# A change to a kernel

A Trainium2 kernel in Tile for eight cores. Each change is traced through the code before it is run; then its result is given, and at the end why.

## The inputs

From the reference program:

~~~python
kernel_name = 'mk_conv_attn_hybrid_d2_conv_nhwc384_r4_77bb5d'
~~~

The reference program's inputs, by name, type and shape, before any split over the cores:

~~~text
x: bfloat16 [8, 32, 32, 96]
L0_conv_Wg: bfloat16 [96, 8]
L0_conv_bg: bfloat16 [8]
L0_conv_W1: bfloat16 [8, 96, 384]
L0_conv_b1: bfloat16 [8, 384]
L0_conv_W2: bfloat16 [8, 384, 96]
L0_conv_b2: bfloat16 [8, 96]
L1_attn_w_attn: bfloat16 [288, 96]
L1_attn_b_attn: bfloat16 [288]
L1_attn_w_proj: bfloat16 [96, 96]
L1_attn_b_proj: bfloat16 [96]
L1_ffn_gate_w: bfloat16 [96, 4]
L1_ffn_gate_b: bfloat16 [4]
L1_ffn_w1: bfloat16 [4, 96, 384]
L1_ffn_b1: bfloat16 [4, 384]
L1_ffn_w2: bfloat16 [4, 384, 96]
L1_ffn_b2: bfloat16 [4, 96]
~~~

## The kernel

This version passes the check below.

~~~python
from contextlib import nullcontext
from concourse import bass, mybir
from concourse.masks import make_identity
from concourse.libnrt import PhysicalAddress, get_dma_mask_from_physical, logical_to_physical_core_id
BF = mybir.dt.bfloat16
F32 = mybir.dt.float32
ACTF = mybir.ActivationFunctionType
ALU = mybir.AluOpType
AX = mybir.AxisListType.X
ENG = mybir.EngineType
def input_shard_spec():
    return {"x": (("core_a", "core_b", "hbm"), None, None, None)}
def kernel(tc, ins, outs):
    nc = tc.nc
    out = outs[0]
    P = 128
    D = 96
    HID = 384
    C = 8
    NE0 = 8
    NE1 = 4
    H = 6
    ins = {k: v[tuple(slice(None) for _ in v.shape)] for k, v in ins.items()}
    out = out[tuple(slice(None) for _ in out.shape)]
    with (
        tc.tile_pool(name="w", bufs=1) as wp,
        tc.tile_pool(name="work", bufs=2) as work,
        tc.tile_pool(name="hbuf", bufs=6) as hp,
        tc.tile_pool(name="pbig", bufs=2, space=bass.MemoryType.PSUM) as pbig,
        tc.tile_pool(name="py", bufs=3, space=bass.MemoryType.PSUM) as py,
        tc.tile_pool(name="psm", bufs=1, space=bass.MemoryType.PSUM) as psm,
        tc.manual_schedule(engines={ENG.Activation, ENG.DVE}),
    ):
        def sm(shape, dt=F32, name="sm"):
            return psm.tile(shape, dt, tag="sm", name=name)
        def yb(shape, dt=F32, name="yb"):
            return py.tile(shape, dt, tag="yb", name=name)
        def mm(o, lhsT, rhs, start=True, stop=True, **kw):
            return nc.tensor.matmul(o, lhsT, rhs, start=start, stop=stop, **kw)
        def blockmask(nblk, per, name):
            t = wp.tile([nblk * per, nblk, D], BF, name=name)
            nc.gpsimd.memset(t[:].rearrange("p a b -> p (a b)").bitcast(F32), 1.0019378662109375)
            nc.gpsimd.affine_select(
                out=t[:], in_=t[:], compare_op=ALU.is_ge, fill=0.0, base=0,
                pattern=[[-per, nblk], [0, D]], channel_multiplier=1,
            )
            nc.gpsimd.affine_select(
                out=t[:], in_=t[:], compare_op=ALU.is_ge, fill=0.0, base=per - 1,
                pattern=[[per, nblk], [0, D]], channel_multiplier=-1,
            )
            return t
        def ones_rows(t, eng):
            eng.memset(t[D : t.shape[0], :].bitcast(F32), 1.0019378662109375)
        x_tok = wp.tile([P, C, D], BF, name="x_tok")
        xf = ins["x"].rearrange("b h w d -> (b h w) d")
        nc.sync.dma_start(out=x_tok[:, 0:4, :], in_=xf[0:512].rearrange("(p c) d -> p c d", c=4))
        nc.scalar.dma_start(
            out=x_tok[:, 4:8, :].rearrange("p (a c) d -> p a c d", a=2),
            in_=xf[512:1024].rearrange("(a p c) d -> p a c d", a=2, c=2),
        )
        w1 = wp.tile([P, NE0, HID], BF, name="w1")
        w1v = ins["L0_conv_W1"].rearrange("e d f -> d e f")
        ones = wp.tile([P, 1], BF, name="ones")
        nc.vector.memset(ones[:], 1.0)
        tbl = wp.tile([P, 1], BF, name="tbl")
        mhalf = wp.tile([P, 8], F32, name="mhalf")
        nc.vector.memset(mhalf[:], -0.5)
        g3 = wp.tile([D, 32, 3], F32, name="g3")
        nc.vector.memset(g3[:], 1.0 / 3072.0)
        nc.vector.memset(w1[D:P].rearrange("p e f -> p (e f)").bitcast(F32), 0.0)
        nc.scalar.dma_start(out=w1[D : D + 1, :, :], in_=ins["L0_conv_b1"].unsqueeze(0))
        wg0 = wp.tile([D + 1, NE0], BF, name="wg0")
        nc.scalar.dma_start(out=wg0[0:D, :], in_=ins["L0_conv_Wg"][:, :])
        nc.sync.dma_start(out=w1[0:D, 0:2, :], in_=w1v[:, 0:2, :])
        nc.scalar.dma_start(out=wg0[D : D + 1, :], in_=ins["L0_conv_bg"].unsqueeze(0))
        nc.scalar.activation(tbl[:], ones[:], ACTF.Gelu)
        w2 = wp.tile([P, NE0, 3, D], BF, name="w2")
        w2v = ins["L0_conv_W2"].rearrange("e (p g) o -> p e g o", g=3)
        nc.scalar.dma_start(out=w2[:, 0:4], in_=w2v[:, 0:4])
        nc.sync.dma_start(out=w1[0:D, 2:8, :], in_=w1v[:, 2:8, :])
        nc.sync.dma_start(out=w2[:, 4:8], in_=w2v[:, 4:8])
        wat = wp.tile([D, 4, D], BF, name="wat")
        nc.sync.dma_start(out=wat[:, 0:3, :], in_=ins["L1_attn_w_attn"].rearrange("(s r) d -> r s d", s=3))
        nc.sync.dma_start(out=wat[:, 3, :], in_=ins["L1_attn_w_proj"][:, :])
        b2r = wp.tile([C * NE0, D], BF, name="b2r")
        nc.sync.dma_start(
            out=b2r[:], in_=ins["L0_conv_b2"].unsqueeze(0).to_broadcast([C, NE0, D])
        )
        waT = wp.tile([D + 1, 4, D], BF, name="waT")
        nc.sync.dma_start(out=waT[D : D + 1, 0:3, :], in_=ins["L1_attn_b_attn"].rearrange("(o s r) -> o s r", o=1, s=3))
        nc.sync.dma_start(out=waT[D : D + 1, 3, :], in_=ins["L1_attn_b_proj"].unsqueeze(0))
        wg1 = wp.tile([D + 1, NE1], BF, name="wg1")
        nc.sync.dma_start(out=wg1[0:D, :], in_=ins["L1_ffn_gate_w"][:, :])
        nc.sync.dma_start(out=wg1[D : D + 1, :], in_=ins["L1_ffn_gate_b"].unsqueeze(0))
        xnT = wp.tile([P, C * P], BF, name="xnT")
        ones_rows(xnT, nc.vector)
        x2T = wp.tile([P, C * P], BF, name="x2T")
        f1 = wp.tile([P, NE1, HID], BF, name="f1")
        nc.vector.memset(f1[D:P].rearrange("p e f -> p (e f)").bitcast(F32), 0.0)
        nc.sync.dma_start(out=f1[0:D, :, :], in_=ins["L1_ffn_w1"].rearrange("e d f -> d e f"))
        nc.sync.dma_start(out=f1[D : D + 1, :, :], in_=ins["L1_ffn_b1"].unsqueeze(0))
        f2 = wp.tile([P, NE1, 3, D], BF, name="f2")
        nc.sync.dma_start(out=f2[:], in_=ins["L1_ffn_w2"].rearrange("e (p g) o -> p e g o", g=3))
        fb2r = wp.tile([4 * NE1, D], BF, name="fb2r")
        nc.sync.dma_start(
            out=fb2r[:], in_=ins["L1_ffn_b2"].unsqueeze(0).to_broadcast([4, NE1, D])
        )
        ones_rows(x2T, nc.vector)
        ident = wp.tile([P, P], BF, name="ident")
        make_identity(nc, ident[:])
        nc.gpsimd.affine_select(
            out=g3[:], in_=g3[:], compare_op=ALU.is_ge, fill=0.0, base=0,
            pattern=[[-3, 32], [0, 3]], channel_multiplier=1,
        )
        nc.gpsimd.affine_select(
            out=g3[:], in_=g3[:], compare_op=ALU.is_ge, fill=0.0, base=2,
            pattern=[[3, 32], [0, 3]], channel_multiplier=-1,
        )
        b2blk = blockmask(C, NE0, "b2blk")
        fb2blk = blockmask(4, NE1, "fb2blk")
        warm = yb([P, 512], F32, "warm")
        for _ in range(5):
            mm(warm[:], ones[:].to_broadcast([P, P]), ones[:].to_broadcast([P, 512]))
        gram = sm([D, D + 1], F32, "gram")
        for i in range(8):
            xc = x_tok[:, i, :]
            mm(gram[:, 0:D], xc, xc, start=(i == 0), stop=(i == 7), skip_group_check=True)
            mm(gram[:, D : D + 1], xc, ones[:], start=False, stop=(i == 7), skip_group_check=True)
        xT_ps = yb([D, C * P], BF, "xT_ps")
        for i in range(8):
            nc.tensor.transpose(xT_ps[:, i * P : (i + 1) * P], x_tok[:, i, :], ident[:])
        junk = work.tile([D, D], F32, name="junk")
        st = work.tile([D, 3], F32, name="st")
        nc.vector.scalar_tensor_tensor(
            out=junk[:], in0=gram[:, 0:D], scalar=1.0, in1=ident[0:D, 0:D],
            op0=ALU.mult, op1=ALU.mult, accum_out=st[:, 1:2],
        )
        nc.vector.tensor_copy(out=st[:, 0:1], in_=gram[:, D : D + 1])
        nc.vector.tensor_scalar(out=st[:, 2:3], in0=gram[:, D : D + 1], scalar1=-1.0, scalar2=None, op0=ALU.mult)
        ones2 = wp.tile([P, 1], BF, name="ones2")
        nc.vector.tensor_copy(out=ones2[0:D], in_=st[:, 0:1])
        nc.vector.memset(ones2[:], 1.0)
        gst_ps = sm([D, 3], F32, "gst_ps")
        mm(gst_ps[:], g3[:].rearrange("p a b -> p (a b)"), st[:])
        for _ in range(4):
            mm(warm[:], ones2[:].to_broadcast([P, P]), ones2[:].to_broadcast([P, 512]))
        gst = work.tile([D, 3], F32, name="gst")
        nc.vector.tensor_copy(out=gst[:], in_=gst_ps[:])
        gvar = work.tile([D, 2], F32, name="gvar")
        nc.vector.scalar_tensor_tensor(
            out=gvar[:, 0:1], in0=gst[:, 0:1], scalar=gst[:, 2:3], in1=gst[:, 1:2],
            op0=ALU.mult, op1=ALU.add,
        )
        nc.vector.tensor_scalar(
            out=gvar[:, 0:1], in0=gvar[:, 0:1], scalar1=0.0, scalar2=1e-5, op0=ALU.max, op1=ALU.add
        )
        nc.gpsimd.tensor_tensor(out=gvar[:, 1:2], in0=gvar[:, 0:1], in1=mhalf[:D, 0:1], op=ALU.pow)
        for hf in range(2):
            hs = slice(hf * 512, hf * 512 + 512)
            nc.vector.tensor_scalar(
                out=xnT[0:D, hs], in0=xT_ps[:, hs], scalar1=gst[:, 2:3], scalar2=gvar[:, 1:2],
                op0=ALU.add, op1=ALU.mult,
            )
        nc.vector.tensor_tensor(
            out=b2blk[:], in0=b2blk[:], in1=b2r[:].unsqueeze(1).to_broadcast([C * NE0, C, D]), op=ALU.mult
        )
        xlT = wp.tile([D + 1, C * P], BF, name="xlT")
        yT = wp.tile([D + 1, C * P], BF, name="yT")
        va = wp.tile([P, C, H, 17], BF, name="va")
        wqk = wp.tile([D + 1, 2, P], BF, name="wqk")
        cbias = wp.tile([P, P], BF, name="cbias")
        kz = wp.tile([P, H, C * P], BF, name="kz")
        hmask = wp.tile([P, H], F32, name="hmask")
        nc.gpsimd.memset(hmask[:], 1.0)
        nc.gpsimd.affine_select(
            out=hmask[:], in_=hmask[:], compare_op=ALU.is_ge, fill=0.0, base=0, pattern=[[-17, H]], channel_multiplier=1,
        )
        nc.gpsimd.affine_select(
            out=hmask[:], in_=hmask[:], compare_op=ALU.is_ge, fill=0.0, base=16, pattern=[[17, H]], channel_multiplier=-1,
        )
        ones_rows(xlT, nc.gpsimd)
        nc.gpsimd.memset(va[:, :, :, 16:17], 1.0)
        nc.gpsimd.memset(wqk[:], 0.0)
        nc.gpsimd.memset(wqk[D : D + 1, 1, 0 : 17 * H].rearrange("p (h d) -> p h d", d=17)[:, :, 0:1], 1.0)
        nc.gpsimd.memset(cbias[:], 0.0)
        nc.gpsimd.affine_select(
            out=cbias[:], in_=cbias[:], compare_op=ALU.is_ge, fill=-1.0e30, base=0,
            pattern=[[1, P]], channel_multiplier=-1,
        )
        nc.gpsimd.memset(kz[:, 0:3].rearrange("p h t -> p (h t)").bitcast(F32), 0.0)
        nc.gpsimd.memset(kz[:, 3:6].rearrange("p h t -> p (h t)").bitcast(F32), 0.0)
        ones_rows(yT, nc.gpsimd)
        lgpad = {}
        for c0, n in ((0, 4), (4, 2), (6, 2)):
            lgpad[c0] = wp.tile([P, n, 8], F32, name="lgpad%d" % c0)
            nc.gpsimd.memset(lgpad[c0][:], -3.0e38)
        acc = wp.tile([P, C, D], F32, name="acc")
        o_sb = wp.tile([P, C, D], BF, name="o_sb")
        gates = {"f": wp.tile([P, C, NE1], F32, name="gf")}
        def top2(lg, nch, E, name):
            m1 = work.tile([P, nch], F32, name=name + "m1")
            nc.vector.tensor_reduce(out=m1[:], in_=lg[:], axis=AX, op=ALU.max)
            l2 = work.tile([P, nch, E], F32, name=name + "l2")
            nc.vector.tensor_tensor(
                out=l2[:], in0=lg[:], in1=m1[:].unsqueeze(2).to_broadcast([P, nch, E]), op=ALU.is_ge
            )
            nc.vector.scalar_tensor_tensor(
                out=l2[:], in0=l2[:], scalar=-3.0e38, in1=lg[:], op0=ALU.mult, op1=ALU.add
            )
            m2 = work.tile([P, nch], F32, name=name + "m2")
            nc.vector.tensor_reduce(out=m2[:], in_=l2[:], axis=AX, op=ALU.max)
            mask = work.tile([P, nch, E], F32, name=name + "mask")
            nc.vector.tensor_tensor(
                out=mask[:], in0=lg[:], in1=m2[:].unsqueeze(2).to_broadcast([P, nch, E]), op=ALU.is_ge
            )
            return m1, m2, mask
        def conv_gates():
            lp = sm([P, C, NE0], F32, "lp")
            for c in range(C):
                mm(lp[:, c, :], xnT[0 : D + 1, c * P : (c + 1) * P], wg0[:])
            lg = work.tile([P, C, NE0], F32, name="clg")
            nc.vector.tensor_copy(out=lg[:], in_=lp[:])
            m1, m2, mask = top2(lg, C, NE0, "c")
            s = work.tile([P, C], F32, name="cs")
            nc.vector.tensor_tensor(out=s[:], in0=m1[:], in1=m2[:], op=ALU.add)
            d = work.tile([P, C, NE0], F32, name="cd")
            nc.vector.scalar_tensor_tensor(
                out=d[:], in0=s[:].unsqueeze(2).to_broadcast([P, C, NE0]), scalar=-0.5, in1=lg[:],
                op0=ALU.mult, op1=ALU.add,
            )
            yield
            t = work.tile([P, C, NE0], F32, name="ct")
            nc.scalar.activation(t[:], d[:], ACTF.Tanh)
            nc.vector.tensor_scalar(out=t[:], in0=t[:], scalar1=0.5, scalar2=0.5, op0=ALU.mult, op1=ALU.add)
            g = work.tile([P, C, NE0], F32, name="cg")
            nc.vector.tensor_tensor(out=g[:], in0=t[:], in1=mask[:], op=ALU.mult)
            gates["c"] = g
        def conv_bias():
            g = gates["c"]
            gb = work.tile([P, C * NE0], BF, name="cgb")
            nc.vector.tensor_copy(out=gb[:], in_=g[:].rearrange("p c e -> p (c e)"))
            gp = sm([C * NE0, P], BF, "gp")
            nc.tensor.transpose(gp[:], gb[:], ident[:])
            gT = work.tile([C * NE0, P], BF, name="cgT")
            nc.vector.tensor_copy(out=gT[:], in_=gp[:])
            gates["bc"] = bc = wp.tile([P, C, D], F32, name="bc")
            for hf in range(2):
                hs = slice(hf * 4, hf * 4 + 4)
                ap = sm([P, 4, D], F32, "ap")
                mm(ap[:], gT[:], b2blk[:, hs, :])
                yield 1
                nc.vector.tensor_tensor(out=bc[:, hs], in0=ap[:], in1=x_tok[:, hs], op=ALU.add)
        def wprep():
            wtp = sm([D, 4, D], BF, "wtp")
            for s in range(4):
                nc.tensor.transpose(wtp[:, s, :], wat[:, s, :], ident[:D, :D])
            nc.vector.tensor_tensor(
                out=fb2blk[:], in0=fb2blk[:], in1=fb2r[:].unsqueeze(1).to_broadcast([4 * NE1, 4, D]), op=ALU.mult
            )
            nc.vector.tensor_copy(out=waT[0:D], in_=wtp[:])
            wv = waT[:, 0:2, :].rearrange("p s (h d) -> p s h d", d=16)
            wo = wqk[:, :, 0 : 17 * H].rearrange("p s (h d) -> p s h d", d=17)
            nc.vector.tensor_scalar(
                out=wo[:, 0, :, 1:17], in0=wv[:, 0], scalar1=0.25, scalar2=None, op0=ALU.mult
            )
            nc.vector.tensor_copy(out=wo[:, 1, :, 1:17], in_=wv[:, 1])
            yield 1
        SAFE = (72.0 / (97.0 * 0.25)) ** 4
        def guard():
            hd16 = wp.tile([D, H, 16], BF, name="hd16")
            nc.gpsimd.memset(hd16[:], 1.0)
            nc.gpsimd.affine_select(
                out=hd16[:], in_=hd16[:], compare_op=ALU.is_ge, fill=0.0, base=0,
                pattern=[[-16, H], [0, 16]], channel_multiplier=1,
            )
            nc.gpsimd.affine_select(
                out=hd16[:], in_=hd16[:], compare_op=ALU.is_ge, fill=0.0, base=15,
                pattern=[[16, H], [0, 16]], channel_multiplier=-1,
            )
            hsum = wp.tile([D, H], F32, name="hsum")
            nc.gpsimd.tensor_copy(out=hsum[:], in_=hd16[:, :, 0])
            yield 2
            gq = sm([D, 2, D], F32, "gq")
            for i in range(2):
                mm(gq[:, i, :], waT[:, i, :], waT[:, i, :], start=i == 0, skip_group_check=True)
            gm = work.tile([D, 2, D], BF, name="gm")
            nc.vector.tensor_tensor(
                out=gm[:], in0=gq[:],
                in1=hd16[:].rearrange("p h d -> p (h d)").unsqueeze(1).to_broadcast([D, 2, D]), op=ALU.mult,
            )
            yield 1
            gp = sm([D, 2, D], F32, "gqk")
            for i in range(2):
                mm(gp[:, i, :], gm[:, i, :], gm[:, 1 - i, :], start=i == 0, skip_group_check=True)
            ga = work.tile([D, D], F32, name="ga")
            nc.vector.tensor_copy(out=ga[:], in_=gp[:, 0, :])
            gj = work.tile([D, D], F32, name="gj")
            gr = work.tile([D, 1], F32, name="gr")
            nc.vector.scalar_tensor_tensor(
                out=gj[:], in0=gp[:, 1, :], scalar=1.0, in1=ga[:], op0=ALU.mult, op1=ALU.mult, accum_out=gr[:],
            )
            yield 1
            gh = sm([1, H], F32, "gh")
            mm(gh[:], gr[:], hsum[:])
            ok = work.tile([1, H], F32, name="ok")
            nc.vector.tensor_scalar(out=ok[:], in0=gh[:], scalar1=SAFE, scalar2=None, op0=ALU.is_le)
            yield 1
            bad = work.tile([1, 1], F32, name="bad")
            nc.vector.tensor_reduce(out=bad[:], in_=ok[:], axis=AX, op=ALU.add)
            flag = wp.tile([1, 1], mybir.dt.int32, name="flag")
            nc.vector.tensor_scalar(
                out=flag[:], in0=bad[:], scalar1=-1.0, scalar2=float(H), op0=ALU.mult, op1=ALU.add
            )
            gates["flag"] = nc.values_load(flag[0:1, 0:1], engines=(ENG.PE, ENG.DVE), min_val=0, max_val=H)
        def shift(c0, n):
            hs = slice(c0 * P, (c0 + n) * P)
            rows = 17 * H
            with tc.If(gates["flag"] > 0):
                mx = work.tile([P, n, H, 2], F32, tag="mx", bufs=1, name="mx")
                nc.vector.memset(mx[:], -3.0e38)
                for h in range(H):
                    qz = work.tile([rows, n * P], BF, tag="qz", bufs=2, name="qz")
                    nc.vector.tensor_scalar(
                        out=qz[:], in0=qf[0:rows, hs], scalar1=hmask[0:rows, h : h + 1], scalar2=None, op0=ALU.mult
                    )
                    for c in range(n):
                        q = c0 + c
                        for i, j0 in enumerate(range(0, q + 1, 4)):
                            js = min(4, q + 1 - j0)
                            rp = sm([P, 4 * P], F32, "rp")
                            mm(rp[:, 0 : js * P], qz[:, c * P : (c + 1) * P], kf[:, j0 * P : (j0 + js) * P],
                               stop=j0 + js <= q, skip_group_check=True)
                            if j0 + js > q:
                                mm(rp[:, (js - 1) * P : js * P], cbias[:], ident[:], start=False, skip_group_check=True)
                            nc.vector.tensor_reduce(
                                out=mx[:, c, h, i : i + 1], in_=rp[:, 0 : js * P], axis=AX, op=ALU.max
                            )
                mn = work.tile([P, n, P], BF, tag="mn", bufs=1, name="mn")
                nc.vector.memset(mn[:], 0.0)
                mv = mn[:, :, 0:rows].rearrange("p c (h d) -> p c h d", d=17)[:, :, :, 0]
                nc.vector.tensor_tensor(out=mv, in0=mx[:, :, :, 0], in1=mx[:, :, :, 1], op=ALU.max)
                nc.vector.tensor_scalar(out=mv, in0=mv, scalar1=-1.0, scalar2=None, op0=ALU.mult)
                sp = sm([P, n * P], F32, "sp")
                mm(sp[:], ident[:], qf[:, hs], stop=False, skip_group_check=True)
                for c in range(n):
                    mm(sp[:, c * P : (c + 1) * P], mn[:, c, :], ident[:], start=False, skip_group_check=True)
                nc.vector.tensor_copy(out=qf[:, hs], in_=sp[:])
        def layernorm(s0, n, dst, name, gaps):
            stt = work.tile([P, n, 6], F32, name=name + "st")
            mvv = work.tile([P, n, 2], F32, name=name + "mv")
            for c in range(n):
                nc.vector.bn_stats(out=stt[:, c, :], in_=acc[:, s0 + c, :])
                if c == 1 and n > 2:
                    yield 1
            for c in range(n):
                nc.vector.bn_aggr(out=mvv[:, c, :], in_=stt[:, c, :])
            ve = work.tile([P, n], F32, name=name + "ve")
            nc.vector.tensor_scalar(out=ve[:], in0=mvv[:, :, 1], scalar1=1e-5, scalar2=None, op0=ALU.add)
            rs = work.tile([P, n], F32, name=name + "rs")
            nc.gpsimd.tensor_tensor(out=rs[:], in0=ve[:], in1=mhalf[:, 0:n], op=ALU.pow)
            yield gaps[0]
            xn = work.tile([P, n, D], BF, name=name + "xn")
            for c in range(n):
                nc.vector.tensor_scalar(
                    out=xn[:, c, :], in0=acc[:, s0 + c, :], scalar1=mvv[:, c, 0:1], scalar2=rs[:, c : c + 1],
                    op0=ALU.subtract, op1=ALU.mult,
                )
                if c == 1 and n > 2:
                    yield 1
            yield gaps[1]
            tp = sm([D, n, P], BF, name + "tp")
            with urgent(s0 if name == "l2" else 0):
                for c in range(n):
                    nc.tensor.transpose(tp[:, c, :], xn[:, c, :], ident[:])
            nc.vector.tensor_copy(out=dst, in_=tp[:])
            yield gaps[2]
        qf = wp.tile([P, C * P], BF, name="qf")
        kf = wp.tile([17 * H, C * P], BF, name="kf")
        def qkv(c0, n, gaps, nk=0, g=2):
            hs = slice(c0 * P, (c0 + n) * P)
            if gaps is not None:
                yield from layernorm(c0, n, xlT[0:D, hs].rearrange("d (p c) -> d c p", c=n), "l1", gaps)
            kp = sm([P, n * P], F32, "kp")
            mm(kp[:], wqk[:, 1, :], xlT[:, hs])
            nc.vector.tensor_copy(out=kf[:, hs], in_=kp[0 : 17 * H, :])
            for h in range(nk):
                nc.vector.tensor_scalar(
                    out=kz[0 : 17 * H, h, hs], in0=kf[:, hs], scalar1=hmask[0 : 17 * H, h : h + 1], scalar2=None,
                    op0=ALU.mult,
                )
            for h in range(nk, H):
                rs = slice(17 * h, 17 * h + 17)
                nc.sync.dma_start(out=kz[rs, h, hs], in_=kf[rs, hs])
            yield g
            qp = sm([P, n * P], F32, "qp")
            mm(qp[:], wqk[:, 0, :], xlT[:, hs])
            nc.vector.tensor_copy(out=qf[:, hs], in_=qp[:])
            yield g
            shift(c0, n)
            yield g
            vp = sm([P, n, D], F32, "vp")
            for c in range(n):
                cc = c0 + c
                mm(vp[:, c, :], xlT[:, cc * P : (cc + 1) * P], waT[:, 2, :])
            nc.vector.tensor_copy(
                out=va[:, c0 : c0 + n, :, 0:16],
                in_=vp[:].rearrange("p c (h d) -> p c h d", h=H),
            )
            yield 1
        def moe_units(s0, n, E, xT, w1t, w2t, gkey, last):
            ts = slice(s0 * P, (s0 + n) * P)
            w = n * P
            per = 1024 // w
            cur = {}
            def make(t):
                items = [divmod(per * t + i, 3) for i in range(per)]
                def produce():
                    hps = pbig.tile([P, 1024], F32, tag="big", name="hps")
                    for i, (e, f) in enumerate(items):
                        wv = w1t[:, e, :].rearrange("p (q g) -> p g q", g=3)
                        mm(hps[:, i * w : i * w + w], wv[:, f, :], xT[:, ts])
                    h = hp.tile([P, 1024], BF, tag="h", name="h")
                    nc.scalar.activation(h[:], hps[:], ACTF.Gelu)
                    cur[t] = h
                def consume():
                    h = cur.pop(t)
                    g = gates[gkey]
                    for i, (e, f) in enumerate(items):
                        if f == 0:
                            cur["y"] = yb([P, n, D], F32, "y")
                        y = cur["y"]
                        for c in range(n):
                            mm(y[:, c, :], h[:, i * w + c * P : i * w + (c + 1) * P], w2t[:, e, f, :],
                               start=(f == 0 and c == 0), stop=(f == 2), skip_group_check=True)
                        if f < 2:
                            continue
                        an = acc[:, s0 : s0 + n]
                        if last and s0 == 6 and e < E - 1:
                            ys = work.tile([P, n, D], BF, tag="ys", bufs=3, name="ys")
                            for c in range(n):
                                nc.scalar.activation(
                                    ys[:, c, :], y[:, c, :], ACTF.Copy, scale=g[:, s0 + c, e : e + 1]
                                )
                            cur.setdefault("ys", []).append(ys)
                            continue
                        if "ys" in cur:
                            bsum = gates["bsum"]
                            for ys in cur["ys"]:
                                mm(bsum[:], ident[:], ys[:], start=False, stop=ys is cur["ys"][-1], skip_group_check=True)
                            nc.vector.tensor_tensor(out=an, in0=an, in1=bsum[:], op=ALU.add)
                        if e < E - (2 if not last else 4 if s0 else 1):
                            split = e == E - (2 if last else 3)
                            if split:
                                tmp = work.tile([P, n, D], F32, tag="part", bufs=2, name="part")
                                cur["part"] = tmp
                            else:
                                tmp = work.tile([P, n, D], F32, tag="tmp", bufs=6, name="tmp")
                            nc.vector.tensor_tensor(
                                out=tmp[:], in0=y[:],
                                in1=g[:, s0 : s0 + n, e : e + 1].to_broadcast([P, n, D]), op=ALU.mult,
                            )
                            hook()
                            if split:
                                continue
                            if not last and e == 0:
                                cur["src"] = gates["bc"][:, s0 : s0 + n] if s0 else tmp[:]
                                if not s0:
                                    continue
                            nc.gpsimd.tensor_tensor(out=an, in0=tmp[:], in1=cur.pop("src", an), op=ALU.add)
                            if not last and not s0 and e == 4:
                                nc.gpsimd.tensor_tensor(out=an, in0=an, in1=gates["bc"][:, 0:n], op=ALU.add)
                            continue
                        dst = (o_sb if last and e == E - 1 else acc)[:, s0 : s0 + n]
                        src = an
                        if not last or not s0:
                            src = cur["part"][:]
                            if last or e == E - 2:
                                dst = src
                        for c in range(n):
                            nc.vector.scalar_tensor_tensor(
                                out=dst[:, c, :], in0=y[:, c, :], scalar=g[:, s0 + c, e : e + 1],
                                in1=src[:, c, :], op0=ALU.mult, op1=ALU.add,
                            )
                            hook()
                        if last and not s0:
                            for c in range(0, n, 2):
                                nc.vector.tensor_tensor(
                                    out=o_sb[:, c : c + 2], in0=src[:, c : c + 2, :], in1=an[:, c : c + 2, :], op=ALU.add
                                )
                                hook()
                        if not last and e == E - 2:
                            nc.vector.tensor_tensor(out=src, in0=src, in1=an, op=ALU.add)
                return produce, consume
            return [make(t) for t in range(E * 3 // per)]
        def urgent(c0):
            return tc.high_priority() if c0 == 6 else nullcontext()
        o_tiles = {}
        last_p = [None]
        def att_units(c0, n, order):
            cur = {"first": True}
            units = []
            banks = []
            for js in order:
                for h in range(H):
                    for j in js:
                        q0 = max(c0, j)
                        w = (c0 + n - q0) * P
                        if not banks or banks[-1][0] + w > 512:
                            banks.append([0, []])
                        banks[-1][1].append((j, h, q0, w, banks[-1][0]))
                        banks[-1][0] += w
            def make(bb):
                total = sum(b[0] for b in bb)
                items = [(j, h, q0, w, o + 512 * i) for i, b in enumerate(bb) for (j, h, q0, w, o) in b[1]]
                assert all(b[0] == 512 for b in bb[:-1])
                key = (bb[0][1][0][0], bb[0][1][0][1], c0)
                def produce():
                    s_ps = pbig.tile([P, 1024], F32, tag="big", name="s_ps")
                    for j, h, q0, w, o in items:
                        mm(s_ps[:, o : o + w], kz[:, h, j * P : (j + 1) * P], qf[:, q0 * P : q0 * P + w],
                           start=o % 512 == 0, stop=j < c0, skip_group_check=True)
                    for b in range(0, total, 512):
                        diag = [o for j, h, q0, w, o in items if j >= c0 and b <= o < b + 512]
                        while diag:
                            k = 1
                            d = P
                            if len(diag) > 1:
                                d = diag[1] - diag[0]
                                while k < len(diag) and diag[k] - diag[k - 1] == d:
                                    k += 1
                            if diag[0] + d * k > b + 512:
                                k = 1
                                d = P
                            ov = s_ps[:, diag[0] : diag[0] + d * k].rearrange("p (k d) -> p k d", d=d)[:, :, 0:P]
                            mm(ov, ident[:], cbias[:].unsqueeze(1).to_broadcast([P, k, P]), start=False,
                               skip_group_check=True)
                            diag = diag[k:]
                    p = hp.tile([P, 1024], BF, tag="h", name="p")
                    nc.scalar.activation(p[:, 0:total], s_ps[:, 0:total], ACTF.Exp)
                    cur[key] = p
                    last_p[0] = p
                def consume():
                    p = cur.pop(key)
                    if cur["first"]:
                        o_tiles[c0] = yb([P, n, H, 17], F32, "o_ps")
                    o_ps = o_tiles[c0]
                    for j, h, q0, w, o in items:
                        for c in reversed(range(q0, c0 + n)):
                            mm(o_ps[:, c - c0, h, :], p[:, o + (c - q0) * P : o + (c - q0 + 1) * P], va[:, j, h, :],
                               start=cur["first"], stop=(j == c), skip_group_check=True)
                            cur["first"] = False
                return produce, consume
            for i in range(0, len(banks), 2):
                units.append(make(banks[i : i + 2]))
            return units
        def att_finish(c0, n, gaps):
            ts = slice(c0 * P, (c0 + n) * P)
            sl = slice(c0, c0 + n)
            o_ps = o_tiles[c0]
            rden = work.tile([P, n, H], F32, name="rden")
            nc.vector.reciprocal(out=rden[:], in_=o_ps[:, :, :, 16])
            y = work.tile([P, n, D], BF, name="yn")
            nc.vector.tensor_tensor(
                out=y[:].rearrange("p c (h d) -> p c h d", h=H), in0=o_ps[:, :, :, 0:16],
                in1=rden[:].unsqueeze(3).to_broadcast([P, n, H, 16]), op=ALU.mult,
            )
            yield gaps[0]
            tp = sm([D, n * P], BF, "ytp")
            if True:
                for c in range(n):
                    nc.tensor.transpose(tp[:, c * P : (c + 1) * P], y[:, c, :], ident[:])
            nc.vector.tensor_copy(out=yT[0:D, ts], in_=tp[:])
            yield gaps[1]
            pp = sm([P, n, D], F32, "pp")
            yv = yT[:, ts].rearrange("d (p c) -> d c p", c=n)
            if True:
                for c in range(n):
                    mm(pp[:, c, :], yv[:, c, :], waT[:, 3, :])
            nc.vector.tensor_tensor(out=acc[:, sl], in0=acc[:, sl], in1=pp[:], op=ALU.add)
            yield from layernorm(
                c0, n, x2T[0:D, ts].rearrange("d (c p) -> d c p", c=n), "l2", gaps[2]
            )
        def ffn_gates(c0, n, gaps, micro):
            sl = slice(c0, c0 + n)
            lp = sm([P, n, NE1], F32, "flg")
            with urgent(c0):
                for c in range(n):
                    mm(lp[:, c, :], x2T[0 : D + 1, (c0 + c) * P : (c0 + c + 1) * P], wg1[:])
            lgp = lgpad[c0]
            lg = lgp[:, :, 0:NE1]
            nc.vector.tensor_copy(out=lg, in_=lp[:])
            mx = work.tile([P, n, 8], F32, name="fmx")
            for c in range(n):
                nc.vector.max(out=mx[:, c, :], in_=lgp[:, c, :])
            d = work.tile([P, n, NE1], F32, name="fd")
            nc.vector.tensor_tensor(
                out=d[:], in0=lg, in1=mx[:, :, 0:1].to_broadcast([P, n, NE1]), op=ALU.subtract
            )
            gx = work.tile([P, 2, n, NE1], F32, name="fgx")
            ex = gx[:, 1]
            yield gaps[0]
            t = work.tile([P, n, NE1], F32, name="ft")
            nc.scalar.activation(t[:], d[:], ACTF.Tanh, scale=0.5)
            mask = work.tile([P, n, NE1], F32, name="fmask")
            nc.vector.tensor_tensor(
                out=mask[:], in0=lg, in1=mx[:, :, 1:2].to_broadcast([P, n, NE1]), op=ALU.is_ge
            )
            yield gaps[1] or micro
            den = work.tile([P, n, NE1], F32, name="fden")
            nc.vector.tensor_scalar(out=den[:], in0=t[:], scalar1=-1.0, scalar2=1.0, op0=ALU.mult, op1=ALU.add)
            yield micro
            nc.vector.reciprocal(out=den[:], in_=den[:])
            yield micro
            nc.vector.scalar_tensor_tensor(
                out=ex, in0=t[:], scalar=1.0, in1=den[:], op0=ALU.add, op1=ALU.mult
            )
            yield micro
            g = gx[:, 0]
            nc.vector.tensor_tensor(out=g, in0=ex, in1=mask[:], op=ALU.mult)
            yield micro
            zs = work.tile([P, 2, n], F32, name="fzs")
            nc.vector.tensor_reduce(out=zs[:], in_=gx[:], axis=AX, op=ALU.add)
            yield micro
            sg = work.tile([P, n], F32, name="fs")
            nc.vector.scalar_tensor_tensor(
                out=sg[:], in0=zs[:, 1], scalar=1e-9, in1=zs[:, 0], op0=ALU.mult, op1=ALU.add
            )
            yield micro
            nc.vector.reciprocal(out=sg[:], in_=sg[:])
            yield micro
            sgb = sg[:].unsqueeze(2).to_broadcast([P, n, NE1])
            gb = work.tile([P, n, NE1], BF, name="fgb")
            nc.vector.tensor_tensor(out=gb[:], in0=g, in1=sgb, op=ALU.mult)
            nc.vector.tensor_tensor(out=gates["f"][:, sl], in0=g, in1=sgb, op=ALU.mult)
            yield gaps[2]
            gp = sm([n * NE1, P], BF, "fgp")
            nc.tensor.transpose(gp[:], gb[:].rearrange("p c e -> p (c e)"), ident[:])
            gt = work.tile([n * NE1, P], BF, name="fgT")
            nc.vector.tensor_copy(out=gt[:], in_=gp[:])
            yield gaps[3]
            ap = sm([P, n, D], F32, "fap")
            mm(ap[:], gt[:], fb2blk[0 : n * NE1, 0:n, :], stop=c0 != 6, skip_group_check=True)
            if c0 == 6:
                gates["bsum"] = ap
                return
            yield gaps[4]
            nc.vector.tensor_tensor(out=acc[:, sl], in0=acc[:, sl], in1=ap[:], op=ALU.add)
            yield 1
        units = []
        starts = []
        for u in (
            moe_units(0, 2, NE0, xnT, w1, w2, "c", False),
            moe_units(2, 2, NE0, xnT, w1, w2, "c", False),
            moe_units(4, 2, NE0, xnT, w1, w2, "c", False),
            moe_units(6, 2, NE0, xnT, w1, w2, "c", False),
            att_units(0, 4, [[0], [1, 3], [2]]),
            att_units(4, 2, [[0], [1], [2], [3], [4], [5]]),
            att_units(6, 2, [[0], [1], [2], [3], [4], [5], [6], [7]]),
            moe_units(0, 4, NE1, x2T, f1, f2, "f", True),
            moe_units(4, 2, NE1, x2T, f1, f2, "f", True),
            moe_units(6, 2, NE1, x2T, f1, f2, "f", True),
        ):
            starts.append(len(units))
            units += u
        n = len(units)
        starts.append(n)
        LOOK = 2
        S = starts
        x4 = xlT[0:D, 0 : 4 * P].rearrange("d (p c) -> d c p", c=4)
        bg = [
            (1, conv_bias(), 5, []),
            (4, wprep(), 12, []),
            (8, guard(), S[3], [1]),
            (S[1] + 1, layernorm(0, 2, x4[:, 0:2, :], "l1", [2, 1, 1]), S[3], []),
            (S[2], layernorm(2, 2, x4[:, 2:4, :], "l1", [2, 1, 1]), S[4], []),
            (S[2], qkv(0, 4, None, 2, 1), S[4], [3, 4]),
            (S[3] + 1, qkv(4, 2, [3, 2, 2], 0, 1), S[5], []),
            (S[4] + 3, qkv(6, 2, [3, 2, 2]), S[6], []),
            (S[5], att_finish(0, 4, [1, 2, [3, 2, 2]]), S[7], []),
            (S[5], ffn_gates(0, 4, [1, 1, 1, 1, 0], 0), S[7], [8]),
            (S[6], att_finish(4, 2, [1, 1, [1, 1, 1]]), S[8], []),
            (S[6], ffn_gates(4, 2, [2, 1, 0, 0, 2], 0), S[8] + 1, [10]),
            (S[7] - 1, att_finish(6, 2, [1, 1, [2, 2, 1]]), S[9], [], True),
            (S[7], ffn_gates(6, 2, [2, 0, 1, 1, 1], "m"), S[9] + LOOK, [12], True),
        ]
        skips = [0] * len(bg)
        done = set()
        micro = set()
        def step(i):
            r = 0
            while r == 0:
                r = next(bg[i][1], None)
            micro.discard(i)
            if r is None:
                done.add(i)
            elif r == "m":
                micro.add(i)
                skips[i] = 0
            else:
                skips[i] = r - 1
        def hook():
            for i in sorted(micro):
                step(i)
        def steps(t, fine):
            for i, b in enumerate(bg):
                if b[0] <= t and i not in done and all(k in done for k in b[3]) and (not fine or len(b) > 4):
                    if skips[i] > 0:
                        skips[i] -= 1
                    else:
                        step(i)
        for u in range(LOOK):
            units[u][0]()
        cg = conv_gates()
        next(cg)
        for t in range(n):
            for i, b in enumerate(bg):
                if b[2] == t + LOOK:
                    for _ in b[1]:
                        pass
                    micro.discard(i)
                    done.add(i)
            if t + LOOK < n:
                units[t + LOOK][0]()
            if t == 0:
                next(cg, None)
            steps(t - 1, True)
            units[t][1]()
            steps(t, False)
            if t + LOOK == S[7] + 1:
                keep = yb([P, 512], F32, "keep")
                pv = last_p[0][:, 0:256].unsqueeze(1).to_broadcast([P, 2, 256])
                for _ in range(4):
                    mm(keep[:], ident[:], pv)
        early = wp.tile([P, 7, 4, D], BF, name="early")
        late = nc.dram_tensor("late", [7, 4 * P, D], BF)
        ov = out.rearrange("r h w d -> r (h w) d")
        groups = [(0, 4), (4, 2), (6, 2)]
        with tc.collective(
            replica_groups=[list(range(8))], shared_outs=[early[:], late[:, :, :]], sems=len(groups)
        ) as cc:
            for arm in tc.SwitchCoreId([ENG.Pool, ENG.SP], n=128):
                rank = arm.logical % 8
                base = arm.logical - rank
                phys0 = logical_to_physical_core_id(base, 0)
                if rank:
                    pa = PhysicalAddress.from_phys(phys0)
                    mask = get_dma_mask_from_physical(int(arm) % 128, phys0)
                    for k, (c0, n) in enumerate(groups):
                        if c0 == 0:
                            dst = early[:, rank - 1]
                        else:
                            dst = late[rank - 1, (c0 - 4) * P : (c0 - 4 + n) * P, :].rearrange("(p c) d -> p c d", c=n)
                        cc.remote_dma(
                            dst, o_sb[:, c0 : c0 + n, :], remote_sem=cc.sems[k],
                            pid=pa.pnc, routing_id=pa.rid, dma_engine_mask=mask,
                        )
                else:
                    cc.wait_entry_barrier(synchronizes=[early[:], late[:, :, :]])
                    total = sum(
                        bin(get_dma_mask_from_physical(logical_to_physical_core_id(base + r, 0), phys0)).count("1")
                        for r in range(1, 8)
                    )
                    for k, (c0, n) in enumerate(groups):
                        ts = slice(c0 * P, (c0 + n) * P)
                        nc.sync.dma_start(
                            out=ov[0, ts].rearrange("(p c) d -> p c d", c=n), in_=o_sb[:, c0 : c0 + n, :]
                        )
                        if c0 == 0:
                            cc.wait_inc(cc.sems[k], total, acquire=[early[:]])
                            nc.sync.dma_start(out=ov[1:8, ts].rearrange("r (p c) d -> p r c d", c=n), in_=early[:])
                        else:
                            src = late[:, (c0 - 4) * P : (c0 - 4 + n) * P, :]
                            cc.wait_inc(cc.sems[k], total, acquire=[src])
                            nc.sync.dma_start(out=ov[1:8, ts], in_=src)
~~~

## The check

Each version is built for the chip and then run in the instruction-level simulator with its race detector on. The run must end, and the outputs must be finite and agree with the reference within bounds. A version can fail by a data race, a semaphore race, a deadlock, NaN or inf, wrong values, a read of memory that it has not written, or a refusal by the build. The simulator fills memory that was never written with NaN and refuses most reads of bytes that still belong to an earlier tile. Tile gives a tile its slot at its first write; tiles of one tag take their slots in the order in which the code first writes them, while other ready work may be reordered; a deadlock over slots is found when the kernel is built. The race detector takes semaphore waits and drains, with what follows from them, as order. Queue order serves between TensorE's matmuls and transposes, except in the row-tile case below; on another engine it does not order a compute instruction's write after an earlier compute instruction's read, whatever the distance. It also counts as data races, when nothing orders them, two engines on one PSUM bank and 32-partition quadrant, reads included; two matmuls from different row tiles of one tiling mode into one bank and quadrant; and two Pool instructions in which different Q7 cores both read or both write the same 16 partitions, the cores being counted from each operand's start partition. A wait on an engine's compute instruction covers its earlier compute instructions. Most reads of SBUF or PSUM bytes last written under another tensor's name are refused, padding included.

## Change 1, to the kernel above

~~~diff
--- before.py
+++ after.py
@@ -679,7 +679,7 @@
             (S[5], att_finish(0, 4, [1, 2, [3, 2, 2]]), S[7], []),
             (S[5], ffn_gates(0, 4, [1, 1, 1, 1, 0], 0), S[7], [8]),
             (S[6], att_finish(4, 2, [1, 1, [1, 1, 1]]), S[8], []),
-            (S[6], ffn_gates(4, 2, [2, 1, 0, 0, 2], 0), S[8] + 1, [10]),
+            (S[6], ffn_gates(4, 2, [2, 1, 0, 0, 3], 0), S[8] + 1, [10]),
             (S[7] - 1, att_finish(6, 2, [1, 1, [2, 2, 1]]), S[9], [], True),
             (S[7], ffn_gates(6, 2, [2, 0, 1, 1, 1], "m"), S[9] + LOOK, [12], True),
         ]
@@ -729,7 +729,7 @@
             if t + LOOK == S[7] + 1:
                 keep = yb([P, 512], F32, "keep")
                 pv = last_p[0][:, 0:256].unsqueeze(1).to_broadcast([P, 2, 256])
-                for _ in range(4):
+                for _ in range(3):
                     mm(keep[:], ident[:], pv)
         early = wp.tile([P, 7, 4, D], BF, name="early")
         late = nc.dram_tensor("late", [7, 4 * P, D], BF)
~~~

### Trace

1. The hunks, in order.
 - Hunk 1: the gap list of `ffn_gates(4, 2, ...)`, `bg` entry 11, ends in 3 instead of 2. It moves the DVE add of `fap` (PSUM tag "sm", one slot) into `acc[:, 4:6]`.
 - Hunk 2: the loop over `mm(keep[:], ident[:], pv)` runs 3 times instead of 4. It touches `keep` (PSUM tag "yb", 3 slots), `ident` and the last `p` (tag "h", 6 slots). No shape or index changes.

2. Unit counts. A conv `moe_units` call has w = 256, per = 4, 24/4 = 6 units, so S[1..4] = 6, 12, 18, 24. `att_units(0,4)`: 6 + 6 + 3 = 15 banks, 8 units, S[5] = 32. `att_units(4,2)`: 12 + 3 + 2 = 17 banks, 9 units, S[6] = 41. `att_units(6,2)`: 18 + 3 + 2 = 23 banks, 12 units, S[7] = 53. The FFN calls have 6, 3 and 3 units: S[8] = 59, S[9] = 62, n = 65.

3. Entry 10 sets when entry 11 starts. It begins at t = 41 with gaps of one everywhere: `rden` and `y` at 41, transposes at 42, `pp` and the statistics at 43, `xn` at 44, `tp` at 45, end at 46. `steps` goes through indices upwards, so entry 11 starts in the same call at 46.

4. Entry 11. At 46 it emits `flg` and the maxima and yields 2; 47 is skipped. At 48 come tanh and mask, and `yield gaps[1] or micro` gives 1. At 49 every yield is 0 until `mm(ap[:], gt[:], ...)` is emitted, then `yield gaps[4]`. Before the change, skips = 1 and the add came at 51. Now `skips[i] = r - 1` is 2; 50 and 51 are skipped and the add comes at 52. Entry 11 ends at 53. Its forced finish would be at t + 2 = S[8] + 1 = 60, t = 58, so the deadline does not act.

5. Does another "sm" tile get its first write while `fap` waits? With one slot, a later tile waits until the add has read `fap`; if DVE, kept in written order, needed that later tile before the add, a cycle would close.
 - Entry 8: 32, 33, 35, 36, 39, 40, 42, end at 44.
 - Entry 9: starts at 44, its `fap` and add both at 48, done at 49, before entry 11's turn.
 - Entry 7 has deadline S[6] = 41, so it is finished by t = 39, with its `shift`. Entries 0 to 6 have earlier deadlines.
 - Entry 12 has b[0] = S[7] - 1 = 52.
 Nothing takes "sm" at 50 or 51.

6. Step 52 is the tight place. Units are consumed first, then `steps(52, False)` steps index 11 before 12. So `nc.vector.tensor_tensor(out=acc[:, sl], in0=acc[:, sl], in1=ap[:], op=ALU.add)` is written first, then entry 12's `rden` and `y`. Those read `o_ps` of tag "yb" and take no "sm". The extra early call is `steps(t - 1, True)`: at t = 52 it passes 51, and 52 <= 51 fails. Entry 12's first "sm" tile is `ytp`, from `steps(52, True)` at t = 53. The slot cycle asked about does not arise. One more skipped step would have put the add after `ytp`'s copy.

7. Does the later add miss a reader of `acc[:, 4:6]`? The layernorm of chunks 4 and 5 read it at 43 and 44, before either placement. The next user is the last MoE on group 4, units 59 to 61, consumed from t = 59. Entry 12 touches `acc[:, 6:8]`, and units 53 to 58 touch chunks 0 to 3. The value seen at 59 is the same. On the same engine, Tile orders the write and read through its recorded dependencies, semaphores included.

8. Does the longer life of `fap` collide in PSUM? It is one bank of its own pool; two live tiles never share one. `gt` (tag "fgT", 2 slots) is read only by the matmul at 49. `gates["f"]` was written at 49, well before 59.

9. The `keep` loop runs at t + 2 = 54, t = 52, after `steps`. Each matmul has default start and stop True and writes all 512 columns, so three leave what four left; by the Trainium skill's PSUM page a starting matmul overwrites. No line reads `keep`. The last attention unit holds one bank of 256 columns, so `pv` over `p[:, 0:256]` reads only bytes that `activation(p[:, 0:total], ...)` wrote at the produce at t = 50. The "h" and "yb" slots are released after the third matmul instead of the fourth; the tile order is the same.

10. What fewer matmuls could cost is warmth: the skill's TensorE page ties the clock to recent activity, which is speed and not value. No semaphore count is hand-written around `keep`; the collective's `sems` and `total` do not depend on either hunk.

11. Weighing: no fault found. The riskiest new placement is the add of `fap` at t = 52, beside the start of entry 12; index order in `steps` puts it before `ytp` takes the only "sm" slot at 53. The forecast is a pass.

Verdict before the run: it passes the check (chance of passing: 96 in 100).

### Result

The version passed the check.

## Why change 1 passed

A near version deadlocked:

~~~text
concourse.bass_interp.DeadlockException: Deadlock detected!
Tile ytp_1895 (needed by I-1896, InstMatmult from kernel.py::571) is waiting for a slot of tag 'sm' of pool 'psm' (bufs=1); all of that tag's slots are held by fap_1846.
Tile y_2006 (needed by I-2007, InstMatmult from kernel.py::39) is waiting for a slot of tag 'yb' of pool 'py' (bufs=3); all of that tag's slots are held by y_1899, y_1934, y_1978.
If the tiles on a line above must be live at the same time, raise bufs= for their tag or give some of them another tag.
Core 0, ins I-1897, InstMatmult from kernel.py::571 deadlocked waiting for instruction I-1896, InstMatmult from kernel.py::571 to start in instruction I-1897
[cut]
~~~

From that version to this one:

~~~diff
--- before.py
+++ after.py
@@ -680,5 +680,5 @@
             (S[5], ffn_gates(0, 4, [1, 1, 1, 1, 0], 0), S[7], [8]),
             (S[6], att_finish(4, 2, [1, 1, [1, 1, 1]]), S[8], []),
-            (S[6], ffn_gates(4, 2, [2, 1, 0, 0, 5], 0), S[8] + 1, [10]),
+            (S[6], ffn_gates(4, 2, [2, 1, 0, 0, 3], 0), S[8] + 1, [10]),
             (S[7] - 1, att_finish(6, 2, [1, 1, [2, 2, 1]]), S[9], [], True),
             (S[7], ffn_gates(6, 2, [2, 0, 1, 1, 1], "m"), S[9] + LOOK, [12], True),
~~~

The riskiest place is the single slot of tag "sm" (`tc.tile_pool(name="psm", bufs=1, ...)`). `fap` is first written at t = 49 and holds that slot until `in0=acc[:, sl], in1=ap[:]` has read it. `tc.manual_schedule(engines={ENG.Activation, ENG.DVE})` keeps DVE in written order, so this add must be written before any DVE instruction that needs a later "sm" tile.

With 3, `skips[i] = r - 1` is 2. Steps 50 and 51 are skipped and the add is written at t = 52. In that same call index 11 precedes index 12, whose first piece takes no "sm" tile. `ytp` comes at t = 53, through `steps(t - 1, True)`, after the add.

With 5, skips is 4 and the add falls at t = 54. By then `ytp` and its `tensor_copy` into `yT` are already written. The copy waits for the transposes, the transposes wait for the slot, the slot waits for the add, and the add stands behind the copy on DVE. The message names the slot link of this cycle: `ytp_1895` waits and `fap_1846` holds; the link through DVE is read from the code. The full "yb" tag is likely a consequence, since DVE also empties the `y` tiles.

The rule comes from the code and the check's text, and the message confirms it. The shorter `keep` loop is harmless because no line reads `keep`.

On a chip. No chip run of this version is shown, and a pass in the simulator leaves that open.

The trace in hindsight. The forecast was right. Step 6 decided it, on the counts of steps 2 to 4: add at t = 52, `ytp` at t = 53. Recounted, S[5] to S[9] are 32, 41, 53, 59 and 62, and n is 65; the times of entries 8 to 12 agree with the code. 

Step 6's "One more skipped step would have put the add after `ytp`'s copy" agrees with the near run with 5, which is two steps more. The value 4 would put the add in `steps(53, False)`, after `steps(52, True)` has emitted `ytp`; by the same count it should deadlock too, but no run of it is shown. The result settles the slot question of steps 5 and 6. No step rested on a left-out line.

To carry over. When a yield gap delays the read that frees a tile of a one-slot tag, count the step at which that read is written. Check that it still precedes the next first write of that tag, including the extra early calls such as `steps(t - 1, True)`.
